# A change to a kernel

A Trainium2 kernel in raw Bass. Each change is traced through the code before it is run; then its result is given, and at the end why.

## The inputs

From the reference program:

~~~python
kernel_name = 'mk_flamingo_gated_d1_seqx_r8_16f9f3'
~~~

The reference program's inputs, by name, type and shape:

~~~text
x: float32 [8, 128, 512]
ctx_4096: float32 [8, 128, 512]
mask_BxSxS2_bk0: bool [8, 128, 128]
g_xattn: float32 [1]
g_ffn: float32 [1]
L0_xattn_position_bias: float32 [32, 128, 128]
L0_xattn_ln_weight: float32 [512]
L0_xattn_w_q: float32 [4096, 512]
L0_xattn_w_k: float32 [4096, 512]
L0_xattn_w_v: float32 [4096, 512]
L0_xattn_w_out: float32 [512, 4096]
L0_ffn_weight: float32 [512, 512]
L0_ffn_weight_scale: float32 [1]
L0_ffn_bias: float32 [512]
~~~

## The kernel

This version passes the check below. Parts that the changes do not touch are left out, as marked.

~~~python
from contextlib import ExitStack
import concourse.bass as bass
from concourse import mybir
ALU = mybir.AluOpType
ACT = mybir.ActivationFunctionType
F32 = mybir.dt.float32
F32R = mybir.dt.float32r
BF16 = mybir.dt.bfloat16
U8 = mybir.dt.uint8
P = 128
BANKS = 8
EPS = 1e-5
# ... lines 13 to 16 left out
class Part:
    def __init__(self, steps, first_step, first_split):
# ... lines 19 to 21 left out
        self.index = {step: n for n, step in enumerate(steps)}
        self.splits = [sum(s[0] not in UNSPLIT for s in steps[:n + 1]) for n in range(len(steps))]
    def bank(self, step):
        return (self.first_step + self.index[step]) % BANKS
    def done(self, step, i=0):
        return self.first_step + self.index[step] + 1 + i * len(self.steps)
    def split(self, step, i=0):
        return self.first_split + self.splits[self.index[step]] + i * self.splits[-1]
    def fillable(self, step, *operands, i=0):
        n = max([self.index[step] - BANKS + 1] + [self.index[s] + 1 for s in operands])
        return max(self.first_step + n, 0) + i * len(self.steps)
def flamingo_layer(nc, x, ctx_rows, mask, g_xattn, g_ffn, pos_bias, ln_weight, w_q, w_k, w_v, w_out,
                   w_ffn, w_ffn_scale, ffn_bias, out):
    B, L, D = x.shape
    HD = w_q.shape[0]
    H = HD // P
    C = D // P
    PAIRS = H // 2
    LOOPS = PAIRS - 2
    HB = B // 2
    assert L == P and D == 4 * P and HB * P == 512
# ... lines 43 to 58 stand in the diff
        ("V", j) for j in range(B // 2)]
    PROJECTIONS = ([("Q", 0, 0), ("Q", 0, 1)] + quarters("A", 0) + quarters("S", 0)
                   + [("Q", 1, 0), ("Q", 1, 1)] + quarters("A", 1)
                   + quarters("S", 1) + [("V", j) for j in range(B // 2)])
    BODY = PROJECTIONS + [("O", b) for b in range(B)]
    TAIL = [("LO", b) for b in range(6)] + [("YT", 0), ("LO", 6), ("LO", 7)]
    for b in range(1, B):
        TAIL += [("YT", b), ("F", b - 1)]
    TAIL += [("F", B - 1)]
    EPILOGUE = (PROJECTIONS[:12] + [("TF", j) for j in range(C)] + PROJECTIONS[12:]
# ... lines 69 to 74 left out
    assert len(ENTRY) % BANKS == 0 and len(BODY) % BANKS == 0 and len(BODY_UNITS) % 2 == 0
# ... lines 76 to 84 left out
    with ExitStack() as stack:
        def sb(name, shape, dtype):
            return stack.enter_context(nc.sbuf_tensor(name, shape, dtype))
        def sem(name):
            return stack.enter_context(nc.semaphore(name))
        banks = [stack.enter_context(nc.psum_tensor(f"bank{k}", [P, 512], F32)) for k in range(BANKS)]
        def halves(name, shape):
            whole = sb(name, [P, 2] + shape[1:], F32R)
            return whole[:, 0], whole[:, 1]
        ctxT = halves("ctxT", [P, C, B * P])
        wqT = halves("wqT", [P, C, P])
        wvT = halves("wvT", [P, C, 2 * P])
# ... lines 97 to 104 stand in the diff
        xT_whole, attnT_whole, v_whole, pT_whole, woT_whole, qT_whole, attn_sum, attn_part, kT, scores_area = layout(
            ("xT", [P, 2, C, B * P], F32R), ("attnT", [P, 2, 2, B * P], F32R), ("v", [P, 2, B, 2 * P], F32R),
            ("pT", [P, 2, B, P], F32R), ("woT", [P, 2, 2, D], F32R), ("qT", [P, 2, B * P], F32R),
            ("attn_sum", [P, 4, 2, P], F32), ("attn_part", [P, 2, 2, P], F32),
            ("kT", [P, 2, 2, B * P], F32R), ("scores_area", [P, 4, 512], F32))
        _, last_rows, _, kept_area, _ = layout(
            ("rows_pad", [P, 2 * 8192 + 4096], F32), ("last_rows", [P, 4, D], F32), ("sum_pad", [P, 1536], F32),
            ("kept_area", [P, 2, 2, B * P], F32), ("scores_pad", [P, 2048], F32))
        sb("overlaid", [P, 2 * 8192 + 4096 + 2048 + 1536 + 4096 + 2048], F32)
        xT, attnT, v, pT, woT, qT, tT, kw = [
            (t[:, 0], t[:, 1]) for t in (xT_whole, attnT_whole, v_whole, pT_whole, woT_whole, qT_whole, tT_whole, kw_whole)]
        last_attnT = (kT[:, :, 0, :], kT[:, :, 1, :])
        woT_of_last = tuple(t.rearrange("p c n -> p (c n)").rearrange("p (s d) -> p s d", s=2) for t in wvT)
        wfT = tuple(t[:, :, 0:D] for t in xT)
        acc = sb("acc", [P, B, D], F32)
        raw = sb("raw", [P, 6, D], F32)
        rows = sb("rows", [P, 2, D], F32)
        blocked = rows
# ... lines 123 to 127 left out
        weight_f32 = sb("weight_f32", [P, 2, C, P], F32)
        probs = scores_area[:, 0:2, :].rearrange("p a (b k) -> p (a b) k", k=P)
        biases = scores_area[:, 2:4, :].rearrange("p a (b k) -> p (a b) k", k=P)
        u3, u4, p1, u2 = [gathered[:, n, :] for n in range(4)]
        ctx_tile = [ctx_area[:, b, :] for b in range(B)]
# ... lines 133 to 135 left out
        y_tile = [rows[:, 0, :], rows[:, 1, :]] + [scores_area[:, n, :] for n in range(4)]
# ... lines 137 to 151 left out
        var_eps = sb("var_eps", [P, B], F32)
        eps_col = sb("eps_col", [P, 1], F32)
        std = sb("std", [P, B], F32)
        rstd = sb("rstd", [P, B], F32)
        sqrt_dummy = sb("sqrt_dummy", [P, 1], F32)
        hvar = sb("hvar", [P, B], F32)
        rms = sb("rms", [P, B], F32)
        rrms = sb("rrms", [P, B], F32)
        shift = sb("shift", [P, B], F32)
        neg_mean = sb("neg_mean", [P, B], F32)
# ... lines 162 to 171 stand in the diff
        kw_ready = {name: sem(f"kw_ready_{name}") for name in ("A1", "S21", "S3", "A22S4")}
        product_done = [None] + [sem(f"product{n}_done") for n in range(1, 8)]
        p1_copied = sem("p1_copied")
        u2_made = sem("u2_made")
        u3_made = sem("u3_made")
        u4_made = sem("u4_made")
        key_blocks = ("C11", "C12", "C21", "C22")
        block_ready = {name: sem(f"ready_{name}") for name in key_blocks}
        block_stored = {name: sem(f"stored_{name}") for name in key_blocks}
# ... lines 181 to 184 left out
        ctx_landed = [sem(f"ctx_landed{b}") for b in range(B)]
# ... lines 186 to 228 left out
        ln_rows_ready = sem("ln_rows_ready")
# ... lines 230 to 246 left out
        def target(part, step):
            kind, n = step[0], step[1]
            bank = banks[part.bank(step)][:, :]
            four = bank.rearrange("p (c n) -> p c n", c=C)
            if kind == "TF":
                return [t[:, :, n * P:(n + 1) * P] for t in wfT] + [four]
            if kind == "PT":
                return [t[:, n * HB:(n + 1) * HB, :] for t in pT] + [four]
            if kind == "V":
                return [t[:, 2 * n:2 * n + 2, :] for t in v] + [bank.rearrange("p (b n) -> p b n", b=2)]
# ... lines 257 to 273 stand in the diff
                return kw_sets[:, u % 2, whole.index(name), :, :]
            return kw_sums[:, ("S3", "S2", "S1").index(name), :, :]
        def key_weight_group(group, u):
            if group == "A1":
                flat, at = kw_sets[:, u % 2, 0:2, :, :], slice(0, 2)
            elif group == "S21":
                flat, at = kw_sums[:, 1:3, :, :], slice(2, 4)
            elif group == "S3":
                flat, at = kw_sums[:, 0:1, :, :], slice(4, 5)
            else:
                flat, at = kw_sets[:, u % 2, 3:5, :, :], slice(5, 7)
            return [t.rearrange("p w c n -> p (w c n)") for t in (flat, kw[0][:, at], kw[1][:, at])]
        def product_bank(product, u):
            return banks[(len(PRODUCTS) * u + PRODUCTS.index(product)) % 6][:, :]
        def key_half(s, half):
            at = slice(half * 512, (half + 1) * 512)
            return kept_area[:, s, 1, at], kT[:, s, 0, at], kT[:, s, 1, at]
        def weight_unit(units, unit):
            kind, s, _ = unit
            flat = weight_f32[:, (units.first_step + units.index[unit]) % 2, :, :]
# ... lines 294 to 299 left out
        def y_target(b):
            return [t[:, :, b * P:(b + 1) * P] for t in ctxT] + [
                banks[tail.bank(("YT", b))][:, :].rearrange("p (c n) -> p c n", c=C)]
        def blocks(part, step):
            bank = banks[part.bank(step)][:, :].rearrange("p (b t n) -> p b t n", b=2, t=2)
# ... lines 305 to 309 left out
        def pT_halves(half):
            return [pT_f32[:, half, :].rearrange("p (b n) -> p b n", b=HB)] + [
                t[:, half * HB:(half + 1) * HB, :] for t in pT]
        block = stack.enter_context(nc.Block())
        @block.sync
        def _(sp):
# ... lines 316 to 318 left out
            def load_q(pair):
                load_blocks(raw_q.rearrange("p c (k a) -> p c k a", a=32), lambda g: wq_blocks[pair, g], wq_landed)
            def load_k(pair):
                load_blocks(raw_k.rearrange("p c (k a) -> p c k a", a=32), lambda g: wk_blocks[pair, g], wk_landed)
            def load_v(pair):
                load_blocks(raw_v.rearrange("p c (k a) -> p c k a", a=32), lambda g: wv_blocks[pair, g], wv_landed)
            def load_o(pair):
                for s in range(2):
                    load_blocks(raw_o[:, s, :].rearrange("p (k a) -> p k a", a=32),
                                lambda g: wo_blocks[pair, g, :, s], wo_landed)
            def load_ctx(b):
                sp.dma_start(ctx_tile[b], ctx_rows[b]).then_inc(ctx_landed[b], 16)
            def load_keys(pair, s):
                sp.dma_start(kept_area[:, s, 1, :], keys[2 * pair + s]).then_inc(keys_landed[s], 16)
            def store_block(name, u):
                s, half = int(name[1]) - 1, int(name[2]) - 1
# ... lines 335 to 346 stand in the diff
                sp.dma_start(acc[:, 2 * j:2 * j + 2, :],
                             x[2 * j:2 * j + 2].rearrange("b p d -> p b d")).then_inc(x_landed[j], 16)
            sp.wait_ge(kw_turned, 4)
            load_k(2)
            sp.dma_start(ln_row, ln_weight.partition_broadcast(P)).then_inc(ln_landed, 16)
            sp.dma_start(mask_u8[:, :, :], mask.rearrange("b q k -> q b k")).then_inc(mask_landed, 16)
            sp.dma_start(pos[:, :, :], pos_pairs[0]).then_inc(pos_landed, 16)
            sp.dma_start(gates[:, 0:1], g_xattn.partition_broadcast(P)).then_inc(gates_landed, 16)
            sp.dma_start(gates[:, 1:2], g_ffn.partition_broadcast(P)).then_inc(gates_landed, 16)
# ... lines 356 to 379 left out
            def load_pos(pair):
                sp.wait_ge(bias_ready, 2 * pair)
                sp.dma_start(pos[:, :, :], pos_pairs[pair]).then_inc(pos_landed, 16)
            def transpose_blocks(pair, s):
                head = 2 * pair + s
# ... lines 385 to 424 left out
            sp.wait_ge(bank_full, epi.done(("TF", C - 1)))
# ... lines 426 to 437 left out
        def _(pool):
# ... lines 439 to 452 left out
            def normalize_probs(head, halves=(0, 1)):
                for half in halves:
                    pool.wait_ge(recips_ready, 2 * head + half + 1)
                    part = probs[:, half * HB:(half + 1) * HB, :]
                    factor = recips[:, half * HB:(half + 1) * HB].unsqueeze(2).to_broadcast([P, HB, P])
                    nc.gpsimd.tensor_tensor(part, part, factor, ALU.mult).then_inc(probs_ready, 1)
            def weight_lo(units, unit, i=0):
                _, flat, hi, lo = weight_unit(units, unit)
                pool.wait_ge(w_hi_ready, units.done(unit, i))
                nc.gpsimd.tensor_tensor(lo, flat, hi.bitcast(F32), ALU.subtract).then_inc(w_ready, 1)
            def attention_lo(step, head):
                hi, lo = attn_slot(step)
                j = step[2]
                pool.wait_ge(attn_hi_ready, 4 * head + j + 1)
                nc.gpsimd.tensor_tensor(lo, attn_sum[:, j, :, :], hi.bitcast(F32),
                                        ALU.subtract).then_inc(attn_ready, 1)
            def transposed_probs_lo(head, half):
# ... lines 470 to 488 stand in the diff
                if name == "S1":
                    pool.wait_ge(kw_turned, 2 * u + 2)
                if u >= 1 and name in ("S1", "S3"):
                    pool.wait_ge(kw_ready["S21" if name == "S1" else "S3"], u)
                if u >= 2 and name == "S4":
                    pool.wait_ge(kw_ready["A22S4"], u - 1)
                if name in ("S2", "S4"):
                    pool.wait_ge(sums_made, 4 * u + (1 if name == "S2" else 2))
                nc.gpsimd.tensor_tensor(key_weights(name, u), key_weights(one, u), key_weights(other, u),
                                        op).then_inc(sums_made, 1)
            def key_weights_lo(group, u):
                flat, hi, lo = key_weight_group(group, u)
                pool.wait_ge(kw_hi[group], u + 1)
                nc.gpsimd.tensor_tensor(lo, flat, hi.bitcast(F32), ALU.subtract).then_inc(kw_ready[group], 1)
            def keys_lo_of(s, pair):
                for half in range(2):
# ... lines 505 to 516 stand in the diff
                    for name in ("S1", "S2", "S3", "S4"):
                        sum_key_weights(name, u + 1)
                    for group in ("A1", "S21", "S3"):
                        key_weights_lo(group, u + 1)
                if u == UNITS - 2:
                    weight_lo(entry_units, ("TQ", 0, 0))
                    keys_lo_of(0, 0)
            weight_lo(entry_units, ("TV", 0, 0))
            pool.wait_ge(mask_ready, 1)
            pool.wait_ge(u3_made, UNITS)
# ... lines 527 to 591 left out
            nc.gpsimd.tensor_tensor(bias_row, bias_row,
                                    tanhs[:, 1:2].to_broadcast([P, D]), ALU.mult).then_inc(gated_bias_ready, 1)
# ... lines 594 to 599 left out
        def _(act):
# ... lines 601 to 603 left out
            def split_hi(part, step, i=0):
                hi, _, bank = target(part, step)
                act.wait_ge(bank_full, part.done(step, i))
                nc.scalar.activation(hi, bank, ACT.Copy).then_inc(hi_ready, 1)
            def weight_hi(units, unit, last_use=None, i=0):
                _, flat, hi, _ = weight_unit(units, unit)
# ... lines 610 to 612 left out
                nc.scalar.activation(hi, flat, ACT.Copy).then_inc(w_hi_ready, 1)
            def attention_part(part, step, i=0):
# ... lines 615 to 618 left out
                nc.scalar.activation(attn_part[:, j % 2, :, :], blocks(part, step)[1],
                                     ACT.Copy).then_inc(attn_part_ready, 1)
            def attention_hi(part, step, i=0):
                act.wait_ge(evacuated, part.done(step, i))
                nc.scalar.activation(attn_slot(step)[0], attn_sum[:, step[2], :, :],
                                     ACT.Copy).then_inc(attn_hi_ready, 1)
# ... lines 625 to 637 left out
            def transposed_probs_hi(head, half, last_read):
                whole, hi, _ = pT_halves(half)
# ... lines 640 to 642 left out
                nc.scalar.activation(hi, whole, ACT.Copy).then_inc(pT_hi_ready, 1)
            def exps(head, halves=(0, 1)):
                for half in halves:
                    act.wait_ge(max_ready, 2 * head + half + 1)
                    for b in range(half * HB, (half + 1) * HB):
# ... lines 648 to 654 left out
            def turn_hi(turn):
                hi, _, bank = turn_target(turn)
                act.wait_ge(turned, turn_index[turn] + 1)
                nc.scalar.activation(hi, bank, ACT.Copy).then_inc(turned_hi, 1)
            def key_weights_hi(group, u):
                flat, hi, _ = key_weight_group(group, u)
                act.wait_ge(*{"A1": (kw_turned, 2 * u + 1), "S21": (sums_made, 4 * u + 2),
                              "S3": (sums_made, 4 * u + 3), "A22S4": (sums_made, 4 * u + 4)}[group])
                if u >= 1:
                    act.wait_ge(product_done[{"A1": 2, "S21": 5, "S3": 7, "A22S4": 3}[group]], u)
                nc.scalar.activation(hi, flat, ACT.Copy).then_inc(kw_hi[group], 1)
            def copy_p1(u):
                act.wait_ge(product_done[1], u + 1)
                if u >= 1:
                    act.wait_ge(u2_made, u)
                nc.scalar.activation(p1, product_bank(1, u), ACT.Copy).then_inc(p1_copied, 1)
            def keys_hi(s, pair):
                for half in range(2):
# ... lines 673 to 686 stand in the diff
                    act.wait_ge(var_ready, 1)
                    nc.scalar.activation(std[:, :], var_eps[:, :], ACT.Sqrt).then_inc(std_ready, 1)
                if u == 4:
                    act.wait_ge(var_ready, 2)
                    nc.scalar.activation(rms[:, :], hvar[:, :], ACT.Sqrt).then_inc(std_ready, 1)
                if 4 <= u < 4 + B:
                    normalize_x(u - 4)
                if u + 1 < UNITS:
                    key_weights_hi("S21", u + 1)
                if 5 <= u < 5 + B:
                    turn_hi(("XT", u - 5))
                if u + 1 < UNITS:
                    key_weights_hi("S3", u + 1)
                    key_weights_hi("A22S4", u + 1)
# ... lines 701 to 766 left out
            for j in range(C):
                hi, _, bank = target(epi, ("TF", j))
                act.wait_ge(bank_full, epi.done(("TF", j)))
                nc.scalar.activation(hi, bank, ACT.Copy, scale=scale_col[:, 0:1]).then_inc(hi_ready, 1)
# ... lines 771 to 782 left out
            def gate_acc(b):
                act.wait_ge(evacuated, epi.done(("O", b)))
                nc.scalar.activation(acc[:, b, :], acc[:, b, :], ACT.Copy,
# ... lines 786 to 793 left out
            def tail_std(b):
# ... lines 795 to 797 left out
                nc.scalar.activation(neg_mean[:, b:b + 1], mean_var[:, b, 0:1], ACT.Copy,
                                     scale=-1.0).then_inc(mean_negated, 1)
            def tail_rows(b):
                act.wait_ge(norm_ready, b + 1)
                act.wait_ge(mean_negated, b + 1)
                nc.scalar.activation(shift[:, b:b + 1], neg_mean[:, b:b + 1], ACT.Copy,
# ... lines 804 to 809 left out
            def split_y_hi(b):
                hi, _, bank = y_target(b)
                act.wait_ge(bank_full, tail.done(("YT", b)))
                nc.scalar.activation(hi, bank, ACT.Copy).then_inc(y_hi_ready, 1)
# ... lines 814 to 826 left out
        def _(pe):
            def transpose_chunks(bank, tile_of, n=C):
                for c in range(n):
                    last = nc.tensor.transpose(bank[:, c * P:(c + 1) * P], tile_of(c), ident[:, :])
                return last
# ... lines 832 to 839 left out
            def both(pair, pick):
                return [pick(t) for t in pair]
            def project(part, step, i, *operands):
                half = step[2]
                pe.wait_ge(evacuated, part.fillable(step, *operands, i=i))
                products(banks[part.bank(step)][:, :],
                         [(both(wqT, lambda t: t[:, c, :]),
                           both(xT, lambda t: t[:, c, half * 512:(half + 1) * 512]))
                          for c in range(C)]).then_inc(bank_full, 1)
            def values(part, j, i, *operands):
                step = ("V", j)
                pe.wait_ge(evacuated, part.fillable(step, *operands, i=i))
                for b in (2 * j, 2 * j + 1):
                    last = products(banks[part.bank(step)][:, (b % 2) * 2 * P:(b % 2 + 1) * 2 * P],
                                    [(both(ctxT, lambda t: t[:, c, b * P:(b + 1) * P]),
                                      both(wvT, lambda t: t[:, c, :])) for c in range(C)])
# ... lines 856 to 859 left out
            def scores(part, s, j, pair, i=0):
                step = ("S", s, j)
                pe.wait_ge(evacuated, part.fillable(step, ("Q", s, j // 2), i=i))
                pe.wait_ge(k_ready, 4 * pair + 2 * s + j // 2 + 1)
                for b in (2 * j, 2 * j + 1):
                    last = two_pass(banks[part.bank(step)][:, (b % 2) * 2 * P:(b % 2 + 1) * 2 * P],
# ... lines 866 to 868 left out
            def attend(part, step, head, i=0):
# ... lines 870 to 876 left out
                for b in (2 * j, 2 * j + 1):
                    last = two_pass(banks[part.bank(step)][:, (b % 2) * 2 * P:(b % 2 + 1) * 2 * P],
                                    both(v, lambda t: t[:, b, s * P:(s + 1) * P]),
                                    pT_whole[:, :, b, :])
                last.then_inc(bank_full, 1)
            def project_out(part, step, attn, wo, i=0):
                b = step[1]
                pe.wait_ge(evacuated, part.fillable(step, i=i))
                products(banks[part.bank(step)][:, :],
                         [(both(attn, lambda t: t[:, s, b * P:(b + 1) * P]),
# ... lines 887 to 905 stand in the diff
                        3: ("S4", ctxT, ctx_quarter(1, 1)), 4: ("A22", tT, lambda t, c: t[:, 3, c, :]),
                        5: ("S1", tT, lambda t, c: t[:, 1, c, :]), 6: ("S2", tT, lambda t, c: t[:, 0, c, :]),
                        7: ("S3", tT, lambda t, c: t[:, 2, c, :])}
            def multiply(product, u):
                group, used, value = {1: ("A1", block_ready["C11"], u), 2: ("A1", u2_made, u),
                                      6: ("S21", block_ready["C22"], u), 5: ("S21", u3_made, u),
                                      7: ("S3", block_ready["C21"], u), 4: ("A22S4", block_ready["C12"], u),
                                      3: ("A22S4", p1_copied, u + 1)}[product]
                pe.wait_ge(kw_ready[group], u + 1)
                if value >= 1:
                    pe.wait_ge(used, value)
                name, rows_T, quarter = OPERANDS[product]
                w = KEY_WEIGHTS.index(name)
                m = 0
                for c in range(2):
                    for s, t in ((0, 0), (0, 1), (1, 0)):
                        last = nc.tensor.matmul(product_bank(product, u), kw[s][:, w, c, :], quarter(rows_T[t], c),
# ... lines 923 to 935 stand in the diff
            pe.wait_ge(block_ready["C22"], UNITS)
            pe.wait_ge(turned_split, len(TURNS))
            pe.wait_ge(w_ready, entry_units.done(("TQ", 0, 0)))
            project(entry, ("Q", 0, 0), 0)
            project(entry, ("Q", 0, 1), 0)
            pe.wait_ge(block_ready["C21"], UNITS)
            pe.wait_ge(block_ready["C12"], UNITS)
            for j in range(B // 2):
                scores(entry, 0, j, 0)
# ... lines 945 to 982 left out
            for j in range(C):
                pe.wait_ge(wf_landed[j // 2], 16)
                pe.wait_ge(evacuated, epi.fillable(("TF", j)))
                transpose_chunks(banks[epi.bank(("TF", j))],
# ... lines 987 to 998 left out
            for half in range(2):
# ... lines 1000 to 1002 left out
                transpose_chunks(banks[epi.bank(step)],
                                 lambda c: probs[:, half * HB + c, :]).then_inc(bank_full, 1)
# ... lines 1005 to 1011 left out
            def bank_freed(n):
                if n < BANKS:
                    pe.wait_ge(evacuated, tail.first_step + n - BANKS + 1)
                else:
                    kind, b = TAIL[n - BANKS]
                    pe.wait_ge({"LO": rows_added, "YT": y_split, "F": finished}[kind], b + 1)
            for n, (kind, b) in enumerate(TAIL):
                step = (kind, b)
                bank_freed(n)
                if kind == "LO":
                    pe.wait_ge(attn_ready, 4 * (H - 1) + b // 2 + 1)
                    products(banks[tail.bank(step)][:, :],
                             [(both(last_attnT, lambda t: t[:, s, b * P:(b + 1) * P]),
                               both(woT_of_last, lambda t: t[:, s, :])) for s in range(2)]).then_inc(bank_full, 1)
                elif kind == "YT":
                    pe.wait_ge(y_ready, b + 1)
                    transpose_chunks(banks[tail.bank(step)],
                                     lambda c: y_tile[b % 6][:, c * P:(c + 1) * P]).then_inc(bank_full, 1)
                else:
                    pe.wait_ge(y_split, b + 1)
                    products(banks[tail.bank(step)][:, :],
                             [(both(ctxT, lambda t: t[:, c, b * P:(b + 1) * P]),
                               both(wfT, lambda t: t[:, c, :])) for c in range(C)]).then_inc(bank_full, 1)
        @block.vector
        def _(dve):
# ... lines 1037 to 1041 left out
            def split_lo(part, step, i=0):
                hi, lo, bank = target(part, step)
                dve.wait_ge(hi_ready, part.split(step, i))
                nc.vector.tensor_tensor(lo, bank, hi.bitcast(F32), ALU.subtract).then_inc(evacuated, 1)
            def transpose_weights(units, unit, landed, i=0):
                source, flat, _, _ = weight_unit(units, unit)
                dve.wait_ge({"TQ": wq_landed, "TV": wv_landed, "TO": wo_landed, "TP": wo_landed}[unit[0]], landed)
                if units is not entry_units or units.index[unit] >= 2:
                    dve.wait_ge(w_ready, units.done(unit, i) - 2)
                nc.vector.transpose(flat, source).then_inc(w_transposed, 1)
            def score_steps(part, s, i, head):
# ... lines 1053 to 1057 left out
                    nc.vector.tensor_tensor(probs[:, 2 * j:2 * j + 2, :], blocks(part, ("S", s, j))[1],
                                            biases[:, 2 * j:2 * j + 2, :], ALU.add).then_inc(score_half_ready, 1)
                def add_first(j):
                    dve.wait_ge(score_half_ready, 4 * head + j + 1)
                    nc.vector.tensor_tensor(probs[:, 2 * j:2 * j + 2, :], blocks(part, ("S", s, j))[0],
                                            probs[:, 2 * j:2 * j + 2, :], ALU.add).then_inc(evacuated, 1)
                def maximum(half):
                    cols = slice(half * HB, (half + 1) * HB)
# ... lines 1066 to 1084 left out
            def block_probs(head, half, first=False):
# ... lines 1086 to 1089 left out
                nc.vector.transpose(blocked[:, half, :].rearrange("p (b n) -> p b n", b=HB),
                                    probs[:, half * HB:(half + 1) * HB, :]).then_inc(probs_blocked, 1)
            def invert_sums(head, half):
                cols = slice(half * HB, (half + 1) * HB)
                dve.wait_ge(exps_ready, 2 * head + half + 1)
                nc.vector.tensor_reduce(safe_sums[:, cols], sums[:, cols, :], mybir.AxisListType.X,
                                        ALU.max).then_inc(sums_safe, 1)
                dve.wait_ge(sums_safe, 2 * head + half + 1)
                nc.vector.reciprocal(recips[:, cols], safe_sums[:, cols]).then_inc(recips_ready, 1)
            def accumulate(part, step, i=0):
                b = step[1]
                dve.wait_ge(bank_full, part.done(step, i))
                nc.vector.tensor_tensor(acc[:, b, :], banks[part.bank(step)][:, :], acc[:, b, :],
                                        ALU.add).then_inc(evacuated, 1)
            def turn_lo(turn):
                _, lo, bank = turn_target(turn)
# ... lines 1106 to 1124 stand in the diff
                    dve.wait_ge(kw_ready["A22S4"], u - 1)
                    dve.wait_ge(sums_made, 4 * (u - 1))
                for s in range(2):
                    nc.vector.transpose(kw_sets[:, u % 2, 2 * s:2 * s + 2, :, :].rearrange("p w c n -> p (w c) n"),
                                        raw_k[:, :, s * P:(s + 1) * P]).then_inc(kw_turned, 1)
            def add_product(product, u, rest, rest_made, total, made):
                dve.wait_ge(product_done[product], u + 1)
                dve.wait_ge(rest_made, u + 1)
                nc.vector.tensor_tensor(total, product_bank(product, u), rest, ALU.add).then_inc(made, 1)
            def add_to_block(name, product, u, rest, rest_made):
                if u >= 1:
                    dve.wait_ge(block_stored[name], 16 * u)
                add_product(product, u, rest, rest_made, staged[:, key_blocks.index(name), :], block_ready[name])
# ... lines 1138 to 1155 left out
                chained(nc.vector.tensor_tensor(rms[:, :], var, rstd[:, :], ALU.mult))
                chained(nc.vector.tensor_tensor(hvar[:, :], rms[:, :], rstd[:, :], ALU.mult))
                nc.vector.tensor_scalar_add(hvar[:, :], hvar[:, :], EPS).then_inc(var_ready, 1)
            def rms_factors():
                dve.wait_ge(std_ready, 2)
                chained(nc.vector.reciprocal(rrms[:, :], rms[:, :]))
            def weigh_rows(b):
                dve.wait_ge(x_normalized, b + 1)
                if b >= 2:
                    dve.wait_ge(turned, turn_index[("XT", b - 2)] + 1)
# ... lines 1166 to 1189 stand in the diff
                    turn_key_weights(u + 2)
                add_to_block("C21", 4, u, u3, u3_made)
                add_to_block("C12", 3, u, u4, u4_made)
                if u < 3:
                    for b in range(3 * u, min(3 * u + 3, B)):
                        row_stats(b)
                if u == 2:
                    variance()
                if u == 3:
# ... lines 1199 to 1205 left out
                if 5 <= u < 5 + B:
                    turn_lo(("XT", u - 5))
# ... lines 1208 to 1239 left out
            for half in range(2):
                landed, hi, lo = key_half(0, half)
                dve.wait_ge(k_hi_ready, 4 + half + 1)
                nc.vector.tensor_tensor(lo, landed, hi.bitcast(F32), ALU.subtract).then_inc(k_ready, 1)
# ... lines 1244 to 1246 left out
            for s in range(2):
                _, flat, hi, lo = weight_unit(entry_units, ("TV", s, 1))
                dve.wait_ge(w_hi_ready, entry_units.done(("TV", s, 1)))
                nc.vector.tensor_tensor(lo, flat, hi.bitcast(F32), ALU.subtract).then_inc(w_ready, 1)
# ... lines 1251 to 1302 left out
            for j in range(C):
                hi, lo, bank = target(epi, ("TF", j))
                dve.wait_ge(hi_ready, epi.split(("TF", j)))
                nc.vector.scalar_tensor_tensor(out=lo, in0=bank, scalar=scale_col[:, 0:1], in1=hi.bitcast(F32),
                                               op0=ALU.mult, op1=ALU.subtract).then_inc(evacuated, 1)
# ... lines 1308 to 1324 left out
            def add_gated(b):
# ... lines 1326 to 1328 left out
                nc.vector.scalar_tensor_tensor(out=acc[:, b, :], in0=banks[tail.bank(step)][:, :],
# ... lines 1330 to 1350 left out
            def finish(b):
# ... lines 1352 to 1354 left out
                nc.vector.scalar_tensor_tensor(out=out_rows[b], in0=banks[tail.bank(step)][:, :],
                                               scalar=tanhs[:, 1:2], in1=out_rows[b],
                                               op0=ALU.mult, op1=ALU.add).then_inc(finished, 1)
            def split_y_lo(b):
                hi, lo, bank = y_target(b)
                dve.wait_ge(y_hi_ready, b + 1)
                nc.vector.tensor_tensor(lo, bank, hi.bitcast(F32), ALU.subtract).then_inc(y_split, 1)
# ... lines 1362 to 1403 left out
~~~

## The check

Each version is built for the chip and then run in the instruction-level simulator with its race detector on. The run must end, and the outputs must be finite and agree with the reference within bounds. A version can fail by a data race, a semaphore race, a deadlock, NaN or inf, wrong values, a read of memory that it has not written, or a refusal by the build. The simulator fills memory that was never written with NaN and refuses most reads of bytes that still belong to an earlier tile.

## Change 1, to the kernel above

~~~diff
--- before.py
+++ after.py
@@ -43,16 +43,9 @@
     UNITS = PAIRS
     PRODUCTS = [1, 2, 6, 5, 7, 4, 3]
     KEY_WEIGHTS = ["A11", "A12", "S2", "S1", "S3", "A22", "S4"]
-    TURNS = []
-    for b in range(HB):
-        TURNS += [("CT", b), ("CT", b + HB)]
-        if b >= 1:
-            TURNS += [("TT", b - 1, 0), ("TT", b - 1, 1)]
-    TURNS += [("TT", HB - 1, 0), ("TT", HB - 1, 1)]
-    CONTEXT_TURNS = len(TURNS)
-    TURNS += [("XT", b) for b in range(B)]
+    CONTEXT_TURNS = [b + far for b in range(HB) for far in (0, HB)]
+    TURNS = [("XT", b) for b in range(B)]
     turn_index = {turn: n for n, turn in enumerate(TURNS)}
-    CONTEXT_IN = turn_index[("CT", B - 1)] + 1
     def quarters(kind, s):
         return [(kind, s, j) for j in range(B // 2)]
     ENTRY = [("Q", 0, 0), ("Q", 0, 1)] + quarters("S", 0) + [("Q", 1, 0), ("Q", 1, 1)] + quarters("S", 1) + [
@@ -97,8 +90,8 @@
         def layout(*tensors):
             with ExitStack() as scope:
                 return [scope.enter_context(nc.sbuf_tensor(*tensor)) for tensor in tensors]
-        ctx_area, t_rows, tT_whole, kw_whole, _, kw_sets, kw_sums, _, staged, gathered = layout(
-            ("ctx_area", [P, B, D], F32), ("t_rows", [P, HB, 4, 2 * P], F32),
+        ctx_area, t_f32, tT_whole, kw_whole, _, kw_sets, kw_sums, _, staged, gathered = layout(
+            ("ctx_area", [P, B, D], F32), ("t_f32", [P, 4, 2, HB * P], F32),
             ("tT", [P, 2, 4, 2, 512], F32R), ("kw", [P, 2, 7, 2, P], F32R), ("kw_pad", [P, 512], F32),
             ("kw_sets", [P, 2, 5, 2, P], F32), ("kw_sums", [P, 3, 2, P], F32), ("kept_pad", [P, 256 + 2048], F32),
             ("staged", [P, 4, 512], F32), ("gathered", [P, 4, 512], F32))
@@ -162,10 +155,22 @@
         bank_full = sem("bank_full")
         hi_ready = sem("hi_ready")
         evacuated = sem("evacuated")
+        ctx_turned = sem("ctx_turned")
+        far_copied = sem("far_copied")
+        near_hi = sem("near_hi")
+        near_split = sem("near_split")
+        far_hi = sem("far_hi")
+        far_split = sem("far_split")
+        t_made = [sem(f"t_made{b}") for b in range(HB)]
+        t21_hi = sem("t21_hi")
+        t21_split = sem("t21_split")
+        t21_split_last = sem("t21_split_last")
+        t34_hi = sem("t34_hi")
+        t34_split_first = sem("t34_split_first")
+        t34_split_last = sem("t34_split_last")
         turned = sem("turned")
         turned_hi = sem("turned_hi")
         turned_split = sem("turned_split")
-        t_rows_made = [sem(f"t_rows_made{b}") for b in range(HB)]
         kw_turned = sem("kw_turned")
         sums_made = sem("sums_made")
         kw_hi = {name: sem(f"kw_hi_{name}") for name in ("A1", "S21", "S3", "A22S4")}
@@ -257,17 +262,19 @@
             assert kind == "Q"
             half = step[2]
             return [t[:, half * 512:(half + 1) * 512] for t in qT] + [bank]
+        def context_target(b):
+            return [t[:, :, b * P:(b + 1) * P] for t in ctxT] + [
+                banks[b][:, :].rearrange("p (c n) -> p c n", c=C)]
+        far_copy = rows.rearrange("p r (h c n) -> p (r h) c n", h=2, c=2)
+        def t_target(b, pair):
+            return [t[:, 2 * pair:2 * pair + 2, :, b * P:(b + 1) * P].rearrange("p t c n -> p (t c) n")
+                    for t in (t_f32, *tT)]
         def turn_bank(turn):
-            n = turn_index[turn]
-            return banks[n % BANKS if n < CONTEXT_TURNS else 6 + n % 2]
+            return banks[6 + turn_index[turn] % 2]
         def turn_target(turn):
-            kind, b = turn[0], turn[1]
+            b = turn[1]
             bank = turn_bank(turn)[:, :].rearrange("p (c n) -> p c n", c=C)
-            rows_at = slice(b * P, (b + 1) * P)
-            if kind == "TT":
-                return [t[:, 2 * turn[2]:2 * turn[2] + 2, :, rows_at].rearrange("p t c n -> p (t c) n")
-                        for t in tT] + [bank]
-            return [t[:, :, rows_at] for t in (xT if kind == "XT" else ctxT)] + [bank]
+            return [t[:, :, b * P:(b + 1) * P] for t in xT] + [bank]
         def key_weights(name, u):
             whole = ("A11", "A12", "A21", "A22", "S4")
             if name in whole:
@@ -335,12 +342,11 @@
                 sp.wait_ge(block_ready[name], u + 1)
                 sp.dma_start(keys[2 * u + s, :, half * 512:(half + 1) * 512],
                              staged[:, key_blocks.index(name), :]).then_inc(block_stored[name], 16)
-            load_ctx(0)
-            load_ctx(HB)
+            for b in CONTEXT_TURNS[0:4]:
+                load_ctx(b)
             load_k(0)
-            for b in range(1, HB):
+            for b in CONTEXT_TURNS[4:B]:
                 load_ctx(b)
-                load_ctx(b + HB)
             sp.wait_ge(kw_turned, 2)
             load_k(1)
             for j in range(B // 2):
@@ -470,19 +476,10 @@
                 whole, hi, lo = pT_halves(half)
                 pool.wait_ge(pT_hi_ready, 2 * head + half + 1)
                 nc.gpsimd.tensor_tensor(lo, whole, hi.bitcast(F32), ALU.subtract).then_inc(pT_ready, 1)
-            def t_rows_of(b):
-                near, far = ctx_tile[b], ctx_tile[b + HB]
-                pool.wait_ge(ctx_landed[b], 16)
-                pool.wait_ge(ctx_landed[b + HB], 16)
-                half = D // 2
-                for at, one, other, made in ((1, far[:, 0:half], near[:, 0:half], 0),
-                                             (2, far[:, half:D], far[:, 0:half], 0),
-                                             (0, far[:, half:D], t_rows[:, b, 1, :], 1),
-                                             (3, near[:, half:D], t_rows[:, b, 0, :], 3)):
-                    if made:
-                        pool.wait_ge(t_rows_made[b], made)
-                    nc.gpsimd.tensor_tensor(t_rows[:, b, at, :], one, other,
-                                            ALU.subtract).then_inc(t_rows_made[b], 1)
+            def t_lo(b, pair, split):
+                whole, hi, lo = t_target(b, pair)
+                pool.wait_ge((t21_hi, t34_hi)[pair], b + 1)
+                nc.gpsimd.tensor_tensor(lo, whole, hi.bitcast(F32), ALU.subtract).then_inc(split, 1)
             def sum_key_weights(name, u):
                 one, other, op = {"S1": ("A21", "A22", ALU.add), "S2": ("S1", "A11", ALU.subtract),
                                   "S3": ("A11", "A21", ALU.subtract), "S4": ("A12", "S2", ALU.subtract)}[name]
@@ -505,12 +502,18 @@
                     landed, hi, lo = key_half(s, half)
                     pool.wait_ge(k_hi_ready, 4 * pair + 2 * s + half + 1)
                     nc.gpsimd.tensor_tensor(lo, landed, hi.bitcast(F32), ALU.subtract).then_inc(k_ready, 1)
-            t_rows_of(1)
-            t_rows_of(2)
-            for name in ("S1", "S2", "S3", "S4"):
-                sum_key_weights(name, 0)
-            for group in ("A1", "S21", "S3"):
-                key_weights_lo(group, 0)
+            t_lo(0, 0, t21_split)
+            t_lo(1, 0, t21_split)
+            sum_key_weights("S1", 0)
+            sum_key_weights("S2", 0)
+            key_weights_lo("A1", 0)
+            t_lo(2, 0, t21_split)
+            key_weights_lo("S21", 0)
+            sum_key_weights("S3", 0)
+            sum_key_weights("S4", 0)
+            t_lo(0, 1, t34_split_first)
+            t_lo(1, 1, t34_split_first)
+            key_weights_lo("S3", 0)
             for u in range(UNITS):
                 key_weights_lo("A22S4", u)
                 if u + 1 < UNITS:
@@ -673,14 +676,40 @@
                     landed, hi, _ = key_half(s, half)
                     act.wait_ge(keys_landed[s], 16 * pair + 16)
                     nc.scalar.activation(hi, landed, ACT.Copy).then_inc(k_hi_ready, 1)
-            for turn in TURNS[:CONTEXT_TURNS]:
-                if turn == ("TT", 2, 0):
-                    key_weights_hi("A1", 0)
-                turn_hi(turn)
-            for group in ("S21", "S3", "A22S4"):
-                key_weights_hi(group, 0)
+            def context_hi(b, ready):
+                hi, _, bank = context_target(b)
+                act.wait_ge(ctx_turned, CONTEXT_TURNS.index(b) + 1)
+                nc.scalar.activation(hi, bank, ACT.Copy).then_inc(ready, 1)
+            def copy_far(b):
+                act.wait_ge(ctx_turned, CONTEXT_TURNS.index(b + HB) + 1)
+                nc.scalar.activation(far_copy[:, b, :, :], context_target(b + HB)[2][:, 0:2, :],
+                                     ACT.Copy).then_inc(far_copied, 1)
+            def t_hi(b, pair):
+                whole, hi, _ = t_target(b, pair)
+                act.wait_ge(t_made[b], 2 * pair + 2)
+                nc.scalar.activation(hi, whole, ACT.Copy).then_inc((t21_hi, t34_hi)[pair], 1)
+            for b in range(2):
+                context_hi(b, near_hi)
+                copy_far(b)
+                t_hi(b, 0)
+                t_hi(b, 1)
+            key_weights_hi("A1", 0)
+            for b in range(2, HB):
+                context_hi(b, near_hi)
+                copy_far(b)
+                t_hi(b, 0)
+            key_weights_hi("S21", 0)
+            copy_p1(0)
+            t_hi(2, 1)
+            t_hi(3, 1)
+            key_weights_hi("S3", 0)
+            key_weights_hi("A22S4", 0)
+            for b in range(HB, B):
+                act.wait_ge(t_made[b - HB], 4)
+                context_hi(b, far_hi)
             for u in range(UNITS):
-                copy_p1(u)
+                if u >= 1:
+                    copy_p1(u)
                 if u + 1 < UNITS:
                     key_weights_hi("A1", u + 1)
                 if u == 3:
@@ -887,19 +916,12 @@
                            both(wo, lambda t: t[:, s, :])) for s in range(2)]).then_inc(bank_full, 1)
             pe.wait_ge(ident_ready, 1)
             def turn(step):
-                n, kind, b = turn_index[step], step[0], step[1]
-                if kind == "CT":
-                    pe.wait_ge(ctx_landed[b], 16)
-                elif kind == "TT":
-                    pe.wait_ge(t_rows_made[b], 4)
-                else:
-                    pe.wait_ge(ln_rows_ready, b + 1)
-                if n >= BANKS:
-                    pe.wait_ge(turned_split, n - BANKS + 1 if n < CONTEXT_TURNS else max(n - 1, CONTEXT_TURNS))
-                tile_of = {"CT": lambda c: ctx_tile[b][:, c * P:(c + 1) * P],
-                           "TT": lambda c: t_rows[:, b, 2 * step[-1] + c // 2, c % 2 * P:(c % 2 + 1) * P],
-                           "XT": lambda c: rows[:, b % 2, c * P:(c + 1) * P]}[kind]
-                transpose_chunks(turn_bank(step), tile_of).then_inc(turned, 1)
+                n, b = turn_index[step], step[1]
+                pe.wait_ge(ln_rows_ready, b + 1)
+                if n >= 2:
+                    pe.wait_ge(turned_split, n - 1)
+                transpose_chunks(turn_bank(step),
+                                 lambda c: rows[:, b % 2, c * P:(c + 1) * P]).then_inc(turned, 1)
             def ctx_quarter(inner, half):
                 return lambda t, c: t[:, 2 * inner + c, half * 512:(half + 1) * 512]
             OPERANDS = {1: ("A11", ctxT, ctx_quarter(0, 0)), 2: ("A12", ctxT, ctx_quarter(1, 0)),
@@ -923,13 +945,18 @@
                                                 start=(m == 0), stop=(m == 5))
                         m += 1
                 last.then_inc(product_done[product], 1)
-            for step in TURNS[:CONTEXT_TURNS]:
-                turn(step)
-            pe.wait_ge(turned_split, CONTEXT_IN)
+            for b in CONTEXT_TURNS:
+                pe.wait_ge(ctx_landed[b], 16)
+                transpose_chunks(banks[b], lambda c: ctx_tile[b][:, c * P:(c + 1) * P]).then_inc(ctx_turned, 1)
+            FIRST_WAITS = {1: [(near_split, HB)], 2: [],
+                           6: [(t21_split, 3), (t21_split_last, 1), (t_made[2], 4)], 5: [(t_made[3], 4)],
+                           7: [(t34_split_first, 2), (t34_split_last, 2), (far_split, 1)], 4: [(far_split, 2)],
+                           3: [(far_split, HB)]}
             for u in range(UNITS):
                 for product in PRODUCTS:
-                    if u == 0 and product == 6:
-                        pe.wait_ge(turned_split, CONTEXT_TURNS)
+                    if u == 0:
+                        for signal, value in FIRST_WAITS[product]:
+                            pe.wait_ge(signal, value)
                     multiply(product, u)
                     if product == 7 and 5 <= u < 5 + B:
                         turn(("XT", u - 5))
@@ -1106,19 +1133,25 @@
                 hi = turn_target(turn)[0]
                 dve.wait_ge(turned_hi, turn_index[turn] + 1)
                 nc.vector.tensor_tensor(lo, bank, hi.bitcast(F32), ALU.subtract).then_inc(turned_split, 1)
-            def t_rows_of(b):
-                near, far = ctx_tile[b], ctx_tile[b + HB]
-                dve.wait_ge(ctx_landed[b], 16)
-                dve.wait_ge(ctx_landed[b + HB], 16)
-                half = D // 2
-                for at, one, other, made in ((1, far[:, 0:half], near[:, 0:half], 0),
-                                             (2, far[:, half:D], far[:, 0:half], 0),
-                                             (0, far[:, half:D], t_rows[:, b, 1, :], 1),
-                                             (3, near[:, half:D], t_rows[:, b, 0, :], 3)):
+            def make_t(b, pair):
+                near, far = context_target(b)[2], context_target(b + HB)[2]
+                at = slice(b * P, (b + 1) * P)
+                dve.wait_ge(far_copied, b + 1)
+                for n, one, other, made in (((1, far_copy[:, b, :, :], near[:, 0:2, :], 0),
+                                             (0, far[:, 2:4, :], t_f32[:, 1, :, at], 1)),
+                                            ((2, far[:, 2:4, :], far_copy[:, b, :, :], 0),
+                                             (3, near[:, 2:4, :], t_f32[:, 0, :, at], 2)))[pair]:
                     if made:
-                        dve.wait_ge(t_rows_made[b], made)
-                    nc.vector.tensor_tensor(t_rows[:, b, at, :], one, other,
-                                            ALU.subtract).then_inc(t_rows_made[b], 1)
+                        dve.wait_ge(t_made[b], made)
+                    nc.vector.tensor_tensor(t_f32[:, n, :, at], one, other, ALU.subtract).then_inc(t_made[b], 1)
+            def context_lo(b, hi_done, n, split):
+                hi, lo, bank = context_target(b)
+                dve.wait_ge(hi_done, n)
+                nc.vector.tensor_tensor(lo, bank, hi.bitcast(F32), ALU.subtract).then_inc(split, 1)
+            def t_lo(b, pair, split):
+                whole, hi, lo = t_target(b, pair)
+                dve.wait_ge((t21_hi, t34_hi)[pair], b + 1)
+                nc.vector.tensor_tensor(lo, whole, hi.bitcast(F32), ALU.subtract).then_inc(split, 1)
             def turn_key_weights(u):
                 dve.wait_ge(wk_landed, 64 * (u + 1))
                 if u >= 2:
@@ -1166,24 +1199,32 @@
                 nc.vector.scalar_tensor_tensor(out=rows[:, b % 2, :], in0=acc[:, b, :],
                                                scalar=rrms[:, b:b + 1], in1=ln_row,
                                                op0=ALU.mult, op1=ALU.mult).then_inc(ln_rows_ready, 1)
-            t_rows_of(0)
-            turn_lo(("CT", 0))
-            turn_lo(("CT", HB))
+            for b in range(2):
+                make_t(b, 0)
+                context_lo(b, near_hi, b + 1, near_split)
+                make_t(b, 1)
             turn_key_weights(0)
-            turn_lo(("CT", 1))
-            turn_lo(("CT", HB + 1))
-            turn_lo(("TT", 0, 0))
-            turn_lo(("TT", 0, 1))
-            t_rows_of(3)
-            for turn in TURNS[6:CONTEXT_TURNS]:
-                if turn == ("TT", 2, 0):
-                    turn_key_weights(1)
-                turn_lo(turn)
+            for b in range(2, HB):
+                make_t(b, 0)
+                context_lo(b, near_hi, b + 1, near_split)
+            t_lo(3, 0, t21_split_last)
+            make_t(2, 1)
+            make_t(3, 1)
             dve.wait_ge(bounds_set, 2)
             for u in range(UNITS):
+                if u == 0:
+                    t_lo(2, 1, t34_split_last)
+                    t_lo(3, 1, t34_split_last)
                 add_to_block("C11", 2, u, p1, p1_copied)
                 add_product(6, u, p1, p1_copied, u2, u2_made)
+                if u == 0:
+                    context_lo(HB, far_hi, 1, far_split)
+                    context_lo(HB + 1, far_hi, 2, far_split)
                 add_product(5, u, u2, u2_made, u4, u4_made)
+                if u == 0:
+                    turn_key_weights(1)
+                    context_lo(HB + 2, far_hi, 3, far_split)
+                    context_lo(HB + 3, far_hi, 4, far_split)
                 add_product(7, u, u2, u2_made, u3, u3_made)
                 add_to_block("C22", 5, u, u3, u3_made)
                 if u + 2 < UNITS:
~~~

### Trace

1. The diff, in order.
   - Constants: `CONTEXT_TURNS` becomes the list [0,4,1,5,2,6,3,7]. `TURNS` keeps only the eight XT turns, and `CONTEXT_IN` goes.
   - Layout: `t_rows` [P,4,4,256] becomes `t_f32` [P,4,2,512].
   - Semaphores: `t_rows_made` becomes `t_made`, and twelve are added.
   - Targets: `context_target` (bank b), `far_copy` (view of `rows`), `t_target`, `turn_bank` (banks 6 and 7).
   - SP: load order of context and `load_k(0)`.
   - Pool: row differences removed, `t_lo` added, key-weight work interleaved.
   - ACT: `context_hi`, `copy_far`, `t_hi`, with `copy_p1(0)` hoisted.
   - PE: eight context transposes and `FIRST_WAITS`.
   - DVE: `make_t`, `context_lo`, `t_lo`, with `turn_key_weights(1)` moved into u=0.

2. Shapes and space. `t_f32` has 4·2·512 = 4096 floats and `t_rows` had 4·4·256 = 4096, so every later offset stands. `far_copy` splits each 512-float row into h=2, c=2, n=128. Strides r=512 and h=256 merge, giving [P,4,2,128] and filling `rows` exactly. In `t_target`, t steps 1024 and c steps 512, so (t c) merges into four groups. All fit.

3. Algebra of `make_t`. Old: t1 = far_lo−near_lo, t2 = far_hi−far_lo, t0 = far_hi−t1, t3 = near_hi−t0. New: n=1 is `far_copy - near[:, 0:2]`, n=0 is `far[:, 2:4] - t_f32[:,1]`, n=2 is `far[:, 2:4] - far_copy`, n=3 is `near[:, 2:4] - t_f32[:,0]`. These are the same four, taken after the transpose instead of before. `t_made[b]` counts 1 (t1), 2 (t0), 3 (t2), 4 (t3). The t0 write waits for 1 and the t3 write waits for 2, each covering the operand just made. `OPERANDS` still reads t index 0 for S2, 1 for S1, 2 for S3 and 3 for A22.

4. Operand legality. Does a DVE instruction take two PSUM tensors? The Trainium skill's PSUM page says the second would be read as zeros. Each of the four pairs one bank view with `far_copy` or `t_f32`, both SBUF. `context_lo` pairs a bank with SBUF `hi`. Pool's `t_lo` uses `t_f32` and `tT` only, so Pool never meets PSUM. ACT writes SBUF.

5. Bank sharing between ACT and DVE. The same page counts even two reads of one bank as a collision. For b=0, ACT reads bank 0 (`context_hi`), then bank 4 (`copy_far`), then increments `far_copied`. DVE's `make_t(0,0)` waits `far_copied` ≥ 1 before touching banks 0 and 4. ACT moves on to banks 1 and 5, and DVE waits for 2 before those. Trips 2 and 3 are the same with banks 2/6 and 3/7. ACT returns to bank 4 only after `act.wait_ge(t_made[b - HB], 4)`, when DVE has finished with it, and DVE returns only after `far_hi`. No overlap.

6. PE overwriting context banks. `product_bank` at u=0 gives product 1→0, 2→1, 6→2, 5→3, 7→4, 4→5, 3→0.
   - Banks 0 and 1: `near_split` ≥ 4 comes from `context_lo(3)`, which on strict-FIFO DVE follows `make_t(0,1)` and `make_t(1,1)`. ACT's reads precede through `near_hi` and `far_copied`.
   - Bank 2: the last read is `make_t(2,1)`, closed by `(t_made[2], 4)`.
   - Bank 3: `(t_made[3], 4)`.
   - Bank 4: `(far_split, 1)`, from `context_lo(4)`.
   - Bank 5: `(far_split, 2)`.
   - Bank 0 again: `p1_copied` ≥ 1.
   - Banks 6 and 7: first XT turn at u=5, after product 3 at u=0 waited `far_split` ≥ 4.
   
   Does DVE's later increment vouch for an earlier read? The VectorE page describes a start only after the pipeline empties for held work, but warns that DRAIN is no visibility fence. The concern there is a following read of a write. Here the earlier instructions are reads on the same strict-FIFO engine; several waited instructions also lie between.

7. Operands of the first products. Products 1 and 2 read `ctxT` columns 0..511, all split by `near_split` = 4. Product 6 reads tT[0]: Pool's lo for b=0,1,2 gives `t21_split` = 3, and DVE's b=3 gives `t21_split_last` = 1. Product 5 follows. Product 7 reads tT[2]: Pool b=0,1 gives 2, and DVE b=2,3 gives 2. Product 4 follows. Product 3 reads far columns with `far_split` = 4. Each lo waited its hi, so the ACT writes are covered. Each split semaphore has one engine as writer, hence no mixed increments.

8. Is there a wait cycle? ACT b=0: `t_hi(0,0)` needs `t_made` 2, `t_hi(0,1)` needs 4. DVE supplies both needing only `far_copied` 1 and `near_hi` 1, already issued. `key_weights_hi("A1",0)` needs `kw_turned` 1, which DVE gives after b=1. Pool: `t_lo(0,0)`, `t_lo(1,0)`, S1, S2, A1 lo, then `t_lo(2,0)` on `t21_hi` 3. ACT reaches that without Pool. ACT's S21 hi needs `sums_made` 2, met earlier on Pool. `copy_p1(0)` needs product 1, which needs `near_split` 4 and Pool's A1 lo; neither waits on it. ACT then gives t34 hi 3 and 4, which DVE's `t_lo(2,1)` and `t_lo(3,1)` want. S3 and S4 sums come after S21 lo, before ACT needs them.

9. Middle of u=0. DVE adds products 2 and 6, then `context_lo(4)`, `context_lo(5)`. PE has issued 6 and 5 without `far_split`, so product 7 is released afterwards. DVE adds 5, then `turn_key_weights(1)` waits `wk_landed` 128. SP's `load_k(1)` waited only `kw_turned` 2. Then `far_split` reaches 4 before product 7's add, and PE's 7, 4, 3 proceed. Pool's next S1 waits `kw_turned` 4, after it has already made A22S4 lo for products 4 and 3. No cycle.

10. Moving `turn_key_weights(1)` also moves SP's `wait_ge(kw_turned, 4)` behind `dve.wait_ge(bounds_set, 2)`. If bounds came from a load issued after that SP wait, it would hang. The producer of `bounds_set` is left out. The x loads, which `row_stats` may want, precede the SP wait, and the printed lines show no cycle.

11. Reuse of `rows`. `far_copy` is written by ACT and last read by DVE's `make_t(3,1)`; the next printed writer, `weigh_rows`, waits for `x_normalized`, which ACT raises only after `t_hi(3,1)` has waited for `t_made[3]` ≥ 4. An earlier writer among left-out lines is not visible. `t_f32` lies under the lo half of `xT`. DVE writes there from u=5, after products 6 and 7 have waited for Pool's reads.

12. XT counts. n now starts at 0, so banks are 6 and 7 as before (16 was even). The wait `n - 1` for n=2 is 1, matching the old 17−16. `len(TURNS)` = 8 equals the total of `turned_split`. For u ≥ 1 `copy_p1` is in its old place, and u=0 runs exactly once.

13. Weighing. No fault found in the printed lines. The riskiest new access is DVE and ACT sharing context banks, then product 6 overwriting bank 2. They are closed by `dve.wait_ge(far_copied, b + 1)`, `act.wait_ge(t_made[b - HB], 4)` and `(t_made[2], 4)`. The residual doubt is the hidden producer of `bounds_set` and FIFO coverage in step 6. The forecast is a pass.

Verdict before the run: it passes the check (chance of passing: 85 in 100).

### Result

The version passed the check. It also gave the right result on a Trainium2 chip.

## Why change 1 passed

A near version failed with a data race:

~~~text
PsumBankConflict: PSUM bank conflict (core 0): DVE READ(bank0) and the earlier Activation READ(bank0) both use PSUM bank 0, partitions 0-31, and nothing orders them: the earlier instruction is Activation instruction #3 and engine DVE is only synchronized with Activation instructions through #2.
Prior Instruction I-1177 : ACT Activation wait:S[ctx_turned]>=1 out=[dt.float32r@ctxT_set:[[8192, 128], [1024, 4], [1, 128]]] in=[dt.float32@bank0_set:[[512, 128], [1, 512]], 0, 1, 0] func=ActivationFunctionType.Copy  update:S[near_hi]++1
[cut]
~~~

From that version to this one:

~~~diff
--- before.py
+++ after.py
@@ -690,12 +690,12 @@
                 nc.scalar.activation(hi, whole, ACT.Copy).then_inc((t21_hi, t34_hi)[pair], 1)
             for b in range(2):
+                context_hi(b, near_hi)
                 copy_far(b)
-                context_hi(b, near_hi)
                 t_hi(b, 0)
                 t_hi(b, 1)
             key_weights_hi("A1", 0)
             for b in range(2, HB):
+                context_hi(b, near_hi)
                 copy_far(b)
-                context_hi(b, near_hi)
                 t_hi(b, 0)
             key_weights_hi("S21", 0)
@@ -706,4 +706,5 @@
             key_weights_hi("A22S4", 0)
             for b in range(HB, B):
+                act.wait_ge(t_made[b - HB], 4)
                 context_hi(b, far_hi)
             for u in range(UNITS):
~~~

It could most easily have broken where ACT and DVE both read a context bank. On ACT, `context_hi(b, near_hi)` reads bank b, then `copy_far(b)` reads bank b + HB and increments `far_copied`. DVE's `make_t(b, 0)` waits on ACT only through `dve.wait_ge(far_copied, b + 1)` before it reads both banks. ScalarE runs in strict FIFO, so the count from the later instruction also covers `context_hi`.

The near version issued `copy_far(b)` first. Its `far_copied` then said nothing of the `context_hi` behind it. The message shows this: DVE READ(bank0) against I-1177, an ACT read of bank 0 that updates `near_hi`, Activation instruction #3, with DVE synchronized through #2, likely `copy_far(0)`. The rule is in both the message and the Trainium skill's PSUM page: two engines on one bank and quadrant collide, reads against reads included.

The added `act.wait_ge(t_made[b - HB], 4)` gives no new order in the printed code. `t_hi(b, 1)` waits `t_made[b]` ≥ 4 for every b from 0 to 3 before the far loop starts. The near version with only that line added was not run.

PE reuse of banks 0 to 5 is held by `FIRST_WAITS`, and the second use of bank 0 by `p1_copied`.

The trace in hindsight. Step 5 decided it: ACT reads "bank 0 (`context_hi`), then bank 4 (`copy_far`), then increments `far_copied`". Recounted: product banks 0, 1, 2, 3, 4, 5, 0; twelve semaphores beside `t_made`; 4096 floats before and after.

Steps 5 and 13 credit `act.wait_ge(t_made[b - HB], 4)` with guarding the far banks. The line holds, but the four `t_hi(b, 1)` waits had already given that order.

Step 10 rested on the left-out producer of `bounds_set`; the run shows no hang there. Step 11 left earlier writers of `rows` unseen, and the check met no race. Step 6 took DVE's later increment to vouch for its earlier reads; both the check and the chip run passed.

To carry over. When one engine reads two PSUM banks and a single count releases another engine onto both, check that the increment sits on the last of those reads, on a later compute instruction of that engine or on a drain behind them. Swapping the two reads leaves every wait value intact and opens a bank conflict.
